# A change to a kernel

A Trainium2 kernel in raw Bass. Each change is traced through the code before it is run; then its result is given, and at the end why.

## The inputs

From the reference program:

~~~python
kernel_name = 'mk_adj_preln_d1_adj_512_981dc4'
_drawn_inputs = setup_inputs
def setup_inputs(seed: int = 0):
    np.random.seed(seed)
    _w = jnp.asarray
    def _rec_inputs():
        import jax
        import jax.numpy as jnp
        _gk = jax.random.key(seed)
        x = 7.22e-05 + 1 * jax.random.normal(jax.random.fold_in(_gk, 1), (16, 1024, 512), jnp.float32)
        _a = jax.random.bernoulli(jax.random.fold_in(_gk, 2), 0.00390625, (16, 1024, 1024))
        _a = jnp.logical_or(_a, jnp.swapaxes(_a, -1, -2))
        _a = jnp.logical_or(_a, jnp.eye(1024, dtype=bool))
        _af = _a.astype(jnp.float32)
        _af = _af * jax.random.uniform(jax.random.fold_in(_gk, 3), (16, 1024, 1024), jnp.float32, 0.05, 1)
        adj = _af
        return x, adj
    x, adj = _rec_inputs()
    def _L0_gnn_setup():
        import jax, jax.numpy as jnp
        import numpy as np
        B, N, D = (8, 2048, 512)
        key = jax.random.key(seed)
        ks = jax.random.split(key, 8)
        scale = 0.5 / np.sqrt(D)
        x = jax.random.normal(ks[0], (B, N, D), dtype=jnp.float32)
        adj = jax.random.uniform(ks[1], (B, N, N), dtype=jnp.float32)
        Wq_w = jax.random.normal(ks[2], (D, D), dtype=jnp.float32) * scale
        Wk_w = jax.random.normal(ks[3], (D, D), dtype=jnp.float32) * scale
        Wv_w = jax.random.normal(ks[4], (D, D), dtype=jnp.float32) * scale
        Wq_b = jnp.zeros((D,), dtype=jnp.float32)
        Wk_b = jnp.zeros((D,), dtype=jnp.float32)
        Wv_b = jnp.zeros((D,), dtype=jnp.float32)
        return {'x': x, 'adj': adj, 'Wq_w': Wq_w, 'Wq_b': Wq_b, 'Wk_w': Wk_w, 'Wk_b': Wk_b, 'Wv_w': Wv_w, 'Wv_b': Wv_b}
    _L0_gnn_all = _L0_gnn_setup()
    _L0_gnn_in = {k: v for k, v in _L0_gnn_all.items() if k in ('Wq_w', 'Wq_b', 'Wk_w', 'Wk_b', 'Wv_w', 'Wv_b', )}
    del _L0_gnn_all
    return {
        "x": x,
        "adj": adj,
        "L0_gnn_Wq_w": _L0_gnn_in["Wq_w"],
        "L0_gnn_Wq_b": _L0_gnn_in["Wq_b"],
        "L0_gnn_Wk_w": _L0_gnn_in["Wk_w"],
        "L0_gnn_Wk_b": _L0_gnn_in["Wk_b"],
        "L0_gnn_Wv_w": _L0_gnn_in["Wv_w"],
        "L0_gnn_Wv_b": _L0_gnn_in["Wv_b"],
    }
def setup_inputs(seed=0):
    import zlib
    import numpy as np
    out = dict(_drawn_inputs(seed))
    spreads = {'L0_gnn_Wq_b': (0.0, 0.1), 'L0_gnn_Wk_b': (0.0, 0.1), 'L0_gnn_Wv_b': (0.0, 0.1)}
    factors = {}
    for name, (base, spread) in spreads.items():
        noise = np.random.default_rng([zlib.crc32(name.encode()), seed]).standard_normal(out[name].shape)
        drawn = base * np.exp(spread * noise) if base else spread * noise
        out[name] = jnp.asarray(drawn.astype(out[name].dtype))
    for name, factor in factors.items():
        out[name] = (out[name] * factor).astype(out[name].dtype)
    return out
~~~

## The kernel

This version passes the check below. Lines that stand in the diff are not repeated here, as marked.

~~~python
from contextlib import ExitStack
import concourse.bass as bass
from concourse import mybir
def adjacency_attention_kernel(nc, x, adj, wq, bq, wk, bk, wv, bv, out):
    ALU = mybir.AluOpType
    ACT = mybir.ActivationFunctionType
    AX = mybir.AxisListType
    F32 = mybir.dt.float32
    F32R = mybir.dt.float32r
    P = 128
    EPS = 1e-5
    B, N, D = x.shape
    BANK = 512
    TILES = N // P
    CH = D // P
    HALVES = N // BANK
    TPH = TILES // HALVES
    GROUPS = CH * HALVES
    UNITS = HALVES * TILES
    SQ = 32
    QUADS = P // SQ
# ... lines 22 to 32 stand in the diff
    with ExitStack() as ctx:
        def sb(name, shape, dt=F32):
            return ctx.enter_context(nc.sbuf_tensor(name, shape, dt))
        def sem(name):
            return ctx.enter_context(nc.semaphore(name))
        mT_hi = sb("mT_hi", [P, CH, D], F32R)
        mT_lo = sb("mT_lo", [P, CH, D], F32R)
        wvT_hi = sb("wvT_hi", [P, CH, D], F32R)
        wvT_lo = sb("wvT_lo", [P, CH, D], F32R)
        hT_hi = sb("hT_hi", [P, CH, N], F32R)
        hT_lo = sb("hT_lo", [P, CH, N], F32R)
        uT_hi = sb("uT_hi", [P, CH, N], F32R)
        uT_lo = sb("uT_lo", [P, CH, N], F32R)
        v_hi = sb("v_hi", [P, TILES, D], F32R)
# ... lines 47 to 53 stand in the diff
        e_sb = sb("e_sb", [P, 2, BANK])
# ... lines 55 to 80 stand in the diff
        biases_loaded = sem("biases_loaded")
        wv_loaded = sem("wv_loaded")
        bv_loaded = sem("bv_loaded")
        x_loaded = [sem("x_half0_loaded"), sem("x_half1_loaded")]
        adj_loaded = [sem("adj_half0_loaded"), sem("adj_half1_loaded")]
        res_loaded = sem("res_loaded")
        out_stored = sem("out_stored")
        consts_ready = sem("consts_ready")
        rstd_ready = sem("rstd_ready")
        sum_ready = sem("sum_ready")
        res_bv_ready = sem("res_bv_ready")
# ... lines 92 to 98 stand in the diff
        row_sums_done = sem("row_sums_done")
        o_done = sem("o_done")
        w_hi_ready = sem("w_hi_ready")
        wb_ready = sem("wb_ready")
        hT_hi_ready = sem("hT_hi_ready")
        uT_hi_ready = sem("uT_hi_ready")
# ... lines 105 to 117 stand in the diff
        v_lo_ready = sem("v_lo_ready")
        adjT_ready = sem("adjT_ready")
        prob_ready = sem("prob_ready")
        pT_lo_ready = sem("pT_lo_ready")
        sumT_done = sem("sumT_done")
        quad_sum_ready = sem("quad_sum_ready")
        row_inv_ready = sem("row_inv_ready")
        out_ready = sem("out_ready")
# ... lines 126 to 138 stand in the diff
                    sp.dma_start(adj_in[g * SQ:(g + 1) * SQ, keys].rearrange("c (m a) j -> c m a j", m=TPH),
                                 adj_blocks[b, keys, g, queries]).then_inc(adj_loaded[keys], 16)
            def load_res(b, half):
                sp.dma_start(res[:, :, :], x_rows[b, :, half].rearrange("p (m d) -> p m d", d=D)
                             ).then_inc(res_loaded, 16)
            def store_last_tiles():
                rows = out_rows[B - 1, :, HALVES - 1].rearrange("p (m d) -> p m d", d=D)
                for m in range(TPH):
                    sp.wait_ge(out_ready, TILES * B - TPH + m + 1)
                    sp.dma_start(rows[:, m], res[:, m]).then_inc(out_stored, 16)
                sp.wait_ge(out_stored, 16 * (HALVES * B - 1 + TPH))
            def store_out(b, half):
                sp.wait_ge(out_ready, TILES * b + TPH * (half + 1))
                sp.dma_start(out_rows[b, :, half].rearrange("p (m d) -> p m d", d=D), res[:, :, :]
                             ).then_inc(out_stored, 16)
# ... lines 154 to 161 stand in the diff
                        store_out(b, 0)
                        load_res(b, 1)
                    if n < HALVES or following:
                        sp.wait_ge(adjT_ready, UNITS * b + TPH * (n + 1))
                        if n < HALVES:
                            load_adj(b, n + HALVES)
                        else:
                            load_adj(b + 1, n - HALVES)
                if following:
                    store_out(b, 1)
                    load_res(b + 1, 0)
                else:
                    store_last_tiles()
            for c in range(CH):
                rows = slice(c * P, (c + 1) * P)
                sp.dma_start(wk_in[:, c], wk[rows, :]).then_inc(wqk_loaded[c], 16)
                sp.dma_start(wq_in[:, c], wq[rows, :]).then_inc(wqk_loaded[c], 16)
            sp.wait_ge(wb_done, 1)
            load_adj(0, 0)
            load_adj(0, 1)
            sp.wait_ge(wvT_done, CH)
            load_res(0, 0)
            with sp.Fori(0, B - 1) as b:
                graph(b, True)
            graph(B - 1, False)
        @block.gpsimd
        def _(pool):
            def reciprocal_std(b):
                pool.wait_ge(var_ready, b + 1)
                pool.tensor_tensor(rstd[:, :], var_eps[:, :], minus_half[:, :], ALU.pow).then_inc(rstd_ready, 1)
            def graph(b, following):
                for half in range(HALVES):
                    for i in range(TILES):
                        u = half * TILES + i
                        if i >= 2:
                            pool.wait_ge(sum_ready, summed(b, u - 1))
                        if u == TILES + 1:
                            pool.wait_ge(sumT_done, HALVES * b + 1)
                        if i >= 1:
                            before = prob[:, (u - 1) % RING] if i == 1 else prob_sum[:, :]
                            pool.wait_ge(prob_ready, UNITS * b + u + 1)
                            pool.tensor_tensor(prob_sum[:, :], before, prob[:, u % RING], ALU.add
                                               ).then_inc(sum_ready, 1)
                        if 2 <= i < 2 + TPH:
                            m = i - 2
                            if m == 0:
# ... lines 208 to 219 stand in the diff
            for a in range(QUADS):
# ... lines 221 to 227 stand in the diff
                graph(b, True)
            graph(B - 1, False)
# ... lines 230 to 238 stand in the diff
                    act.wait_ge(v_done, TILES * b + i + 1)
                    act.activation(v_hi[:, i], work[:, V_BANK[i]], ACT.Copy).then_inc(v_hi_ready, 1)
                for g in range(GROUPS):
                    act.wait_ge(uT_done, GROUPS * b + g + 1)
                    half, c = divmod(g, CH)
                    act.activation(uT_hi[:, c, half * BANK:(half + 1) * BANK], work[:, U_BANK[g]], ACT.Identity,
                                   bias=a_col[:, c:c + 1]).then_inc(uT_hi_ready, 1)
                act.wait_ge(s_ready, b + 1)
                for u in range(UNITS):
                    i = u % TILES
                    if u >= 2:
                        act.wait_ge(prob_ready, UNITS * b + u - 1)
                    act.wait_ge(scores_done, UNITS * b + u + 1)
                    act.activation(e_sb[:, u % 2], work[:, u % 2], ACT.Exp, bias=s_col[:, i:i + 1]
# ... lines 253 to 268 stand in the diff
            act.wait_ge(mT_done, 1)
# ... lines 270 to 276 stand in the diff
                act.wait_ge(wvT_done, c + 1)
                act.activation(wvT_hi[:, c], o_ps[:, WV_BANK[c]], ACT.Copy).then_inc(w_hi_ready, 1)
            for g in range(GROUPS):
                hidden_hi(0, g)
            act.wait_ge(wb_ready, 1)
            with act.Fori(0, B - 1) as b:
                graph(b, True)
# ... lines 284 to 320 stand in the diff
                if m == 0:
                    dve.wait_ge(adj_loaded[keys], 16 * QUADS * (HALVES * b + queries + 1))
                if u >= RING:
                    dve.wait_ge(sum_ready, summed(b, u - RING))
                    dve.wait_ge(pT_lo_ready, UNITS * b + u - RING + 1)
                dve.transpose(prob[:, u % RING].rearrange("p (n c) -> p n c", c=SQ),
                              adj_in[:, keys].rearrange("p n (r m) -> p n r m", m=TPH)[:, :, :, m]
# ... lines 328 to 341 stand in the diff
                    last = dve.reciprocal(row_inv[rows, half * TPH:(half + 1) * TPH], sums[rows, :, a])
                last.then_inc(row_inv_ready, 1)
                dve.wait_ge(row_inv_ready, HALVES * b + half + 1)
                for m in range(TPH):
                    n = half * TPH + m
                    dve.wait_ge(res_bv_ready, TILES * b + n + 1)
                    dve.wait_ge(o_done, TILES * b + n + 1)
                    dve.scalar_tensor_tensor(out=res[:, m], in0=o_ps[:, m], scalar=row_inv[:, n:n + 1],
                                             in1=res[:, m], op0=ALU.mult, op1=ALU.add).then_inc(out_ready, 1)
            def graph(b, following):
                for i in range(TILES):
# ... lines 353 to 358 stand in the diff
                    cols = slice(half * BANK, (half + 1) * BANK)
                    dve.scalar_tensor_tensor(out=uT_lo[:, c, cols], in0=work[:, U_BANK[g]],
                                             scalar=a_col[:, c:c + 1], in1=uT_hi[:, c, cols].bitcast(F32),
# ... lines 362 to 367 stand in the diff
                    dve.tensor_tensor(prob[:, u % RING], e_sb[:, u % 2], prob[:, u % RING], ALU.mult
# ... lines 369 to 434 stand in the diff
        @block.tensor
        def _(pe):
            def product(out_ps, lhs_hi, lhs_lo, rhs_hi, rhs_lo, first, last):
# ... lines 438 to 449 stand in the diff
                else:
                    pe.wait_ge(exp_ready, UNITS * b + u - 1)
                half, i = divmod(u, TILES)
                if u == TPH:
                    pe.wait_ge(uT_lo_ready, GROUPS * b + GROUPS)
                keys = slice(i * P, (i + 1) * P)
                queries = slice(half * BANK, (half + 1) * BANK)
                for c in range(CH):
                    last = product(work[:, u % 2], uT_hi[:, c, keys], uT_lo[:, c, keys],
                                   hT_hi[:, c, queries], hT_lo[:, c, queries], c == 0, c == CH - 1)
# ... lines 460 to 466 stand in the diff
                half, i = divmod(u, TILES)
                pe.wait_ge(pT_lo_ready, UNITS * b + u + 1)
                for m in range(TPH):
                    if half and i == 0:
                        pe.wait_ge(out_ready, TILES * b + m + 1)
                    last = product(o_ps[:, m], pT_hi[:, u % RING, m * P:(m + 1) * P],
                                   pT_lo[:, u % RING, m * P:(m + 1) * P],
                                   v_hi[:, i], v_lo[:, i], i == 0, i == TILES - 1)
                    if i == TILES - 1:
# ... lines 476 to 486 stand in the diff
                        last = product(work[:, V_BANK[i]], hT_hi[:, c, rows], hT_lo[:, c, rows],
                                       wvT_hi[:, c], wvT_lo[:, c], c == 0, c == CH - 1)
                    last.then_inc(v_done, 1)
                for g in range(GROUPS):
                    half, c_out = divmod(g, CH)
                    if g < 4:
                        pe.wait_ge(v_lo_ready, TILES * b + TILES - 3 + g)
                    else:
                        pe.wait_ge(uT_lo_ready, GROUPS * b + g - 3)
                    cols = slice(half * BANK, (half + 1) * BANK)
                    outs = slice(c_out * P, (c_out + 1) * P)
                    for c in range(CH):
# ... lines 499 to 556 stand in the diff
_INS = ['x', 'adj', 'L0_gnn_Wq_w', 'L0_gnn_Wq_b', 'L0_gnn_Wk_w', 'L0_gnn_Wk_b', 'L0_gnn_Wv_w', 'L0_gnn_Wv_b']
def kernel(**inputs):
    import numpy as _np
    import concourse.bacc as _bacc
    from concourse import mybir as _mybir
    from concourse.bass_utils import run_bass_kernel_spmd as _run
    nc = _bacc.Bacc("TRN2", target_bir_lowering=False, num_devices=1)
    arrays, args = {}, []
    for name in _INS:
        a = _np.ascontiguousarray(inputs[name])
        arrays[f"in_{name}_dram"] = a
        args.append(nc.dram_tensor(f"in_{name}_dram", a.shape, _mybir.dt.from_np(a.dtype), kind="ExternalInput").ap())
    shape = tuple(inputs['x'].shape)
    args.append(nc.dram_tensor("out_0_dram", shape, _mybir.dt.float32, kind="ExternalOutput").ap())
    adjacency_attention_kernel(nc, *args)
    r = _run(nc, [arrays], core_ids=[0])
    return r.results[0]["out_0_dram"]
~~~

## The check

Each version is built for the chip and then run in the instruction-level simulator with its race detector on. The run must end, and the outputs must be finite and agree with the reference within bounds. A version can fail by a data race, a semaphore race, a deadlock, NaN or inf, wrong values, a read of memory that it has not written, or a refusal by the build. The simulator fills memory that was never written with NaN and refuses most reads of bytes that still belong to an earlier tile.

## Change 1, to the kernel above

~~~diff
--- before.py
+++ after.py
@@ -22,11 +22,14 @@
     RING = 4
     LAG = 3
     assert D == BANK and HALVES == 2 and TPH == CH == QUADS == 4 and B % 2 == 0
-    H_BANK = [(0, 1, 3)[g % 3] for g in range(GROUPS)]
+    BLOCKS = TILES * QUADS
+    BPH = BLOCKS // HALVES
     U_BANK = [(3, 0, 1, 2)[g % 4] for g in range(GROUPS)]
     V_BANK = U_BANK
     SUM_BANK = 2
+    MEAN_AT, VAR_AT = 64, 128
     WV_BANK = (2, 3, 0, 1)
+    x_blocks = x.rearrange("b (M a c m) (g j) -> b M g c m a j", M=HALVES, a=QUADS, m=TPH, g=QUADS)
     x_rows = x.rearrange("b (M p m) d -> b p M (m d)", p=P, m=TPH)
     out_rows = out.rearrange("b (M p m) d -> b p M (m d)", p=P, m=TPH)
     adj_blocks = adj.rearrange("b (Q a c m) (K g j) -> b K g Q c m a j", Q=HALVES, a=QUADS, m=TPH, K=HALVES, g=QUADS)
@@ -47,7 +50,7 @@
         v_lo = sb("v_lo", [P, TILES, D], F32R)
         pT_hi = sb("pT_hi", [P, RING, BANK], F32R)
         pT_lo = sb("pT_lo", [P, RING, BANK], F32R)
-        xn = sb("xn", [P, TILES, D])
+        xn = sb("xn", [P, BLOCKS, P])
         res = sb("res", [P, TPH, D])
         adj_in = sb("adj_in", [P, HALVES, TILES * QUADS // 2, P])
         prob = sb("prob", [P, RING, BANK])
@@ -55,26 +58,33 @@
         prob_sum = sb("prob_sum", [P, BANK])
         ident = sb("ident", [P, P])
         fold = sb("fold", [P, P])
-        c_rep = sb("c_rep", [P, D])
+        c_block = sb("c_block", [P, P])
         bv_rep = sb("bv_rep", [P, D])
-        products = sb("products", [P, D])
+        spare = sb("spare", [P, BANK])
         a_col = sb("a_col", [P, CH])
         bqk = sb("bqk", [P, 1])
         bq_col = sb("bq_col", [P, CH])
         bk_col = sb("bk_col", [P, CH])
-        stats = sb("stats", [P, TILES, 6])
-        mean_var = sb("mean_var", [P, TILES, 2])
-        var_eps = sb("var_eps", [P, TILES])
-        minus_half = sb("minus_half", [P, TILES])
-        rstd = sb("rstd", [P, TILES])
-        s_raw = sb("s_raw", [P, TILES])
+        stats = sb("stats", [P, BLOCKS, 2, 3])
+        means, squares = stats[:, :, :, 1], stats[:, :, :, 2]
+        block_sum = sb("block_sum", [P, BLOCKS])
+        mean = sb("mean", [P, BLOCKS])
+        dev = sb("dev", [P, BLOCKS, 2])
+        dev_sq = sb("dev_sq", [P, BLOCKS, 2])
+        var_eps = sb("var_eps", [P, BLOCKS])
+        minus_half = sb("minus_half", [P, BLOCKS])
+        rstd = sb("rstd", [P, BLOCKS])
+        s_block = sb("s_block", [P, BLOCKS])
         s_col = sb("s_col", [P, TILES])
         quad_sum = sb("quad_sum", [P, TILES * QUADS // 2])
         row_inv = sb("row_inv", [P, TILES])
         wk_in = adj_in[:, 0].rearrange("p (c e) q -> p c (e q)", c=CH)
         wq_in = adj_in[:, 1].rearrange("p (c e) q -> p c (e q)", c=CH)
         wv_in = res
-        bq_rep = e_sb[:, 0].rearrange("p (c q) -> p c q", c=CH)
+        wk_bq = e_sb[:, 0]
+        wq_bk = e_sb[:, 1]
+        ones = prob[:, RING - 1, 0:P]
+        bq_bk = block_sum
         work = ctx.enter_context(nc.psum_tensor("work", [P, 4, BANK], F32))
         o_ps = ctx.enter_context(nc.psum_tensor("o_ps", [P, TPH, BANK], F32))
         wqk_loaded = [sem(f"wqk{c}_loaded") for c in range(CH)]
@@ -92,7 +102,9 @@
         mT_done = sem("mT_done")
         wb_done = sem("wb_done")
         wvT_done = sem("wvT_done")
-        hT_done = sem("hT_done")
+        mean_done = sem("mean_done")
+        var_done = sem("var_done")
+        s_done = sem("s_done")
         uT_done = sem("uT_done")
         v_done = sem("v_done")
         scores_done = sem("scores_done")
@@ -105,13 +117,16 @@
         v_hi_ready = sem("v_hi_ready")
         exp_ready = sem("exp_ready")
         pT_hi_ready = sem("pT_hi_ready")
-        bq_rep_ready = sem("bq_rep_ready")
+        y_ready = sem("y_ready")
         w_lo_ready = sem("w_lo_ready")
         stats_done = sem("stats_done")
-        mean_var_done = sem("mean_var_done")
+        mean_sum_ready = sem("mean_sum_ready")
+        var_step_done = sem("var_step_done")
+        var_sum_ready = sem("var_sum_ready")
         var_ready = sem("var_ready")
         xn_ready = sem("xn_ready")
-        s_raw_done = sem("s_raw_done")
+        xnT_ready = sem("xnT_ready")
+        s_block_ready = sem("s_block_ready")
         s_ready = sem("s_ready")
         hT_lo_ready = sem("hT_lo_ready")
         uT_lo_ready = sem("uT_lo_ready")
@@ -126,13 +141,19 @@
         def summed(b, u):
             half, i = divmod(u, TILES)
             return (TILES - 1) * (HALVES * b + half) + max(i, 1)
+        def xnT(b, g):
+            if g < CH and not (isinstance(b, int) and b == 0):
+                return spare[:, :]
+            return prob[:, g % RING]
         block = ctx.enter_context(nc.Block())
         @block.sync
         def _(sp):
             def load_x(b):
                 for half in range(HALVES):
-                    sp.dma_start(xn[:, half * TPH:(half + 1) * TPH], x_rows[b, :, half]
-                                 .rearrange("p (m d) -> p m d", d=D)).then_inc(x_loaded[half], 16)
+                    for g in range(QUADS):
+                        sp.dma_start(xn[g * SQ:(g + 1) * SQ, half * BPH:(half + 1) * BPH]
+                                     .rearrange("c (m a) j -> c m a j", m=TPH),
+                                     x_blocks[b, half, g]).then_inc(x_loaded[half], 16)
             def load_adj(b, n):
                 queries, keys = divmod(n, HALVES)
                 for g in range(QUADS):
@@ -154,8 +175,8 @@
                 sp.wait_ge(out_stored, 16 * HALVES * b + 16 * (half + 1))
             def graph(b, following):
                 if following:
-                    sp.wait_ge(hT_done, GROUPS * b + GROUPS)
-                    sp.wait_ge(s_raw_done, TILES * b + TILES)
+                    sp.wait_ge(xnT_ready, GROUPS * b + GROUPS)
+                    sp.wait_ge(s_block_ready, BLOCKS * b + BLOCKS)
                     load_x(b + 1)
                 for n in range(2 * HALVES):
                     if n == HALVES + 1:
@@ -208,12 +229,13 @@
                                 pool.wait_ge(res_loaded, 16 * HALVES * b + 16 * (half + 1))
                             pool.tensor_tensor(res[:, m], res[:, m], bv_rep[:, :], ALU.add
                                                ).then_inc(res_bv_ready, 1)
-                        if following and u == TPH + 3:
+                        if following and u == TILES:
                             reciprocal_std(b + 1)
             pool.memset(ident[:, :], 0.0).then_inc(consts_ready, 1)
             pool.memset(minus_half[:, :], -0.5).then_inc(consts_ready, 1)
             pool.memset(fold[:, :], 0.0).then_inc(consts_ready, 1)
-            pool.wait_ge(consts_ready, 3)
+            pool.memset(ones, 1.0).then_inc(consts_ready, 1)
+            pool.wait_ge(consts_ready, 4)
             pool.affine_select(out=ident[:, :], in_=ident[:, :], compare_op=ALU.not_equal, fill=1.0,
                                base=0, pattern=[[-1, P]], channel_multiplier=1).then_inc(consts_ready, 1)
             fold_blocks = fold[:, :].rearrange("p (a r) -> p a r", r=SQ)
@@ -221,7 +243,7 @@
                 pool.affine_select(out=fold_blocks, in_=fold_blocks, compare_op=ALU.not_equal, fill=1.0,
                                    base=-a * SQ, pattern=[[0, QUADS], [-1, SQ]], channel_multiplier=1
                                    ).then_inc(consts_ready, 1)
-                pool.wait_ge(consts_ready, 5 + a)
+                pool.wait_ge(consts_ready, 6 + a)
             reciprocal_std(0)
             pool.wait_ge(bv_loaded, 16)
             with pool.Fori(0, B - 1) as b:
@@ -230,9 +252,9 @@
         @block.scalar
         def _(act):
             def hidden_hi(b, g):
-                act.wait_ge(hT_done, GROUPS * b + g + 1)
+                act.wait_ge(xnT_ready, GROUPS * b + g + 1)
                 half, c = divmod(g, CH)
-                act.activation(hT_hi[:, c, half * BANK:(half + 1) * BANK], work[:, H_BANK[g]], ACT.Relu
+                act.activation(hT_hi[:, c, half * BANK:(half + 1) * BANK], xnT(b, g), ACT.Relu
                                ).then_inc(hT_hi_ready, 1)
             def graph(b, following):
                 for i in range(TILES):
@@ -253,16 +275,20 @@
                                    ).then_inc(exp_ready, 1)
                     act.wait_ge(prob_ready, UNITS * b + u + 1)
                     act.activation(pT_hi[:, u % RING], prob[:, u % RING], ACT.Copy).then_inc(pT_hi_ready, 1)
+                    if following and u >= UNITS - CH:
+                        hidden_hi(b + 1, u - (UNITS - CH))
                 if following:
-                    for g in range(GROUPS):
+                    for g in range(CH, GROUPS):
                         hidden_hi(b + 1, g)
             act.dma_start(bk_col[:, :], bk.rearrange("(c p) -> p c", p=P), allow_slow_non_contiguous=True
                           ).then_inc(biases_loaded, 16)
             act.dma_start(bq_col[:, :], bq.rearrange("(c p) -> p c", p=P), allow_slow_non_contiguous=True
                           ).then_inc(biases_loaded, 16)
             for half in range(HALVES):
-                act.dma_start(xn[:, half * TPH:(half + 1) * TPH],
-                              x_rows[0, :, half].rearrange("p (m d) -> p m d", d=D)).then_inc(x_loaded[half], 16)
+                for g in range(QUADS):
+                    act.dma_start(xn[g * SQ:(g + 1) * SQ, half * BPH:(half + 1) * BPH]
+                                  .rearrange("c (m a) j -> c m a j", m=TPH),
+                                  x_blocks[0, half, g]).then_inc(x_loaded[half], 16)
             act.dma_start(wv_in[:, :, :], wv.rearrange("(c p) d -> p c d", p=P)).then_inc(wv_loaded, 16)
             act.dma_start(bv_rep[:, :], bv.rearrange("(a d) -> a d", a=1).partition_broadcast(P)
                           ).then_inc(bv_loaded, 16)
@@ -270,7 +296,9 @@
             for c in range(CH):
                 act.activation(mT_hi[:, c], work[:, c], ACT.Copy).then_inc(w_hi_ready, 1)
             act.wait_ge(wb_done, 1)
-            act.activation(c_rep[:, :], o_ps[:, 0], ACT.Copy)
+            for g in range(QUADS):
+                rows = slice(g * SQ, (g + 1) * SQ)
+                act.activation(c_block[rows, :], o_ps[rows, 0, g * P:(g + 1) * P], ACT.Copy)
             act.activation(a_col[:, :], o_ps[:, 1, 0:CH], ACT.Copy)
             act.activation(bqk[:, :], o_ps[:, 1, CH:CH + 1], ACT.Copy).then_inc(wb_ready, 1)
             for c in range(CH):
@@ -284,37 +312,77 @@
             graph(B - 1, False)
         @block.vector
         def _(dve):
-            def row_stats(tiles):
-                for i in tiles:
-                    dve.bn_stats(stats[:, i], xn[:, i]).then_inc(stats_done, 1)
-            def mean_and_variance(tiles):
-                for i in tiles:
-                    dve.bn_aggr(mean_var[:, i], stats[:, i]).then_inc(mean_var_done, 1)
-            def variance(b):
-                dve.wait_ge(mean_var_done, TILES * b + TILES)
-                dve.tensor_scalar(var_eps[:, :], mean_var[:, :, 1], EPS, None, ALU.add).then_inc(var_ready, 1)
-            def normalise(tiles):
-                for i in tiles:
-                    dve.tensor_scalar(xn[:, i], xn[:, i], mean_var[:, i, 0:1], rstd[:, i:i + 1],
+            def row_stats(blocks):
+                for n in blocks:
+                    dve.bn_stats(stats[:, n], xn[:, n]).then_inc(stats_done, 1)
+            def mean_sums(b):
+                dve.wait_ge(stats_done, BLOCKS * b + BLOCKS)
+                dve.reduce_sum(block_sum[:, :], means, axis=AX.X).then_inc(mean_sum_ready, 1)
+            def deviations(b, bank):
+                step = [4 * b]
+                def then_wait(ins):
+                    step[0] = step[0] + 1
+                    ins.then_inc(var_step_done, 1)
+                    dve.wait_ge(var_step_done, step[0])
+                parts = 2 * QUADS
+                dve.wait_ge(mean_done, b + 1)
+                then_wait(dve.tensor_scalar(mean[:, :], bank[:, MEAN_AT:MEAN_AT + BLOCKS], 1.0 / parts, None, ALU.mult))
+                then_wait(dve.tensor_tensor(dev[:, :, :], means, mean[:, :].unsqueeze(2).broadcast_to([P, BLOCKS, 2]),
+                                            ALU.subtract))
+                then_wait(dve.scalar_tensor_tensor(out=dev_sq[:, :, :], in0=dev[:, :, :], scalar=float(D // parts),
+                                                   in1=dev[:, :, :], op0=ALU.mult, op1=ALU.mult))
+                then_wait(dve.tensor_tensor(dev_sq[:, :, :], dev_sq[:, :, :], squares, ALU.add))
+                dve.reduce_sum(block_sum[:, :], dev_sq[:, :, :], axis=AX.X).then_inc(var_sum_ready, 1)
+            def variance(b, bank):
+                dve.wait_ge(var_done, b + 1)
+                dve.tensor_scalar(var_eps[:, :], bank[:, VAR_AT:VAR_AT + BLOCKS], 1.0 / D, EPS, ALU.mult, ALU.add
+                                  ).then_inc(var_ready, 1)
+            def normalise(blocks):
+                for n in blocks:
+                    dve.tensor_scalar(xn[:, n], xn[:, n], mean[:, n:n + 1], rstd[:, n:n + 1],
                                       ALU.subtract, ALU.mult).then_inc(xn_ready, 1)
-            def key_terms(b, tiles):
-                for i in tiles:
-                    dve.wait_ge(xn_ready, TILES * b + i + 1)
-                    if not (isinstance(b, int) and b == i == 0):
-                        dve.wait_ge(s_raw_done, TILES * b + i)
-                    dve.scalar_tensor_tensor(out=products[:, :], in0=xn[:, i], scalar=0.0, in1=c_rep[:, :],
-                                             op0=ALU.max, op1=ALU.mult, accum_out=s_raw[:, i:i + 1]
-                                             ).then_inc(s_raw_done, 1)
+            def key_terms(b, blocks):
+                for n in blocks:
+                    if n == 0:
+                        dve.wait_ge(xn_ready, BLOCKS * b + BLOCKS)
+                    else:
+                        dve.wait_ge(s_block_ready, BLOCKS * b + n)
+                    dve.scalar_tensor_tensor(out=spare[:, 0:P], in0=xn[:, n], scalar=0.0, in1=c_block[:, :],
+                                             op0=ALU.max, op1=ALU.mult, accum_out=s_block[:, n:n + 1]
+                                             ).then_inc(s_block_ready, 1)
             def key_bias(b):
-                dve.wait_ge(s_raw_done, TILES * b + TILES)
-                dve.tensor_scalar(s_col[:, :], s_raw[:, :], bqk[:, 0:1], None, ALU.add).then_inc(s_ready, 1)
+                dve.wait_ge(s_done, b + 1)
+                sums = o_ps[:, 0, 0:BLOCKS].rearrange("p (i a) -> p i a", a=QUADS)
+                for a in range(QUADS):
+                    rows = slice(a * SQ, (a + 1) * SQ)
+                    last = dve.tensor_scalar(s_col[rows, :], sums[rows, :, a], bqk[rows, 0:1], None, ALU.add)
+                last.then_inc(s_ready, 1)
+            def transpose_xn(b, g):
+                half, c = divmod(g, CH)
+                dve.wait_ge(xn_ready, BLOCKS * b + BPH * (half + 1))
+                first = isinstance(b, int) and b == 0
+                if (g >= 1 and not first) or g >= RING:
+                    dve.wait_ge(hT_lo_ready, GROUPS * b + (g if g < CH else g - RING + 1))
+                if g >= CH and not first:
+                    dve.wait_ge(sum_ready, summed(b - 1, UNITS - RING + g % RING))
+                    dve.wait_ge(pT_lo_ready, UNITS * b - RING + g % RING + 1)
+                blocks = xn[:, half * BPH:(half + 1) * BPH].rearrange("p n (r e) -> p n r e", e=CH)
+                dve.transpose(xnT(b, g).rearrange("p (n c) -> p n c", c=SQ), blocks[:, :, :, c]
+                              ).then_inc(xnT_ready, 1)
             def hidden_lo(b, g):
                 dve.wait_ge(hT_hi_ready, GROUPS * b + g + 1)
                 half, c = divmod(g, CH)
                 cols = slice(half * BANK, (half + 1) * BANK)
-                dve.scalar_tensor_tensor(out=hT_lo[:, c, cols], in0=work[:, H_BANK[g]], scalar=0.0,
+                dve.scalar_tensor_tensor(out=hT_lo[:, c, cols], in0=xnT(b, g), scalar=0.0,
                                          in1=hT_hi[:, c, cols].bitcast(F32), op0=ALU.max, op1=ALU.subtract
                                          ).then_inc(hT_lo_ready, 1)
+            def hidden_half(b, half):
+                groups = range(half * CH, (half + 1) * CH)
+                transpose_xn(b, groups[0])
+                for g in groups:
+                    if g + 1 in groups:
+                        transpose_xn(b, g + 1)
+                    hidden_lo(b, g)
             def transpose_adj(b, u):
                 queries, i = divmod(u, TILES)
                 keys, m = divmod(i, TPH)
@@ -328,14 +396,14 @@
                               ).then_inc(adjT_ready, 1)
             def quadrant_sums(b, half):
                 dve.wait_ge(sum_ready, summed(b, TILES * (half + 1) - 1))
-                dve.transpose(products[:, :].rearrange("p (n c) -> p n c", c=SQ),
+                dve.transpose(spare[:, :].rearrange("p (n c) -> p n c", c=SQ),
                               prob_sum[:, :].rearrange("p (n r) -> p n r", r=SQ)).then_inc(sumT_done, 1)
                 dve.wait_ge(sumT_done, HALVES * b + half + 1)
-                dve.reduce_sum(quad_sum[:, :], products[:, :].rearrange("p (n c) -> p n c", c=SQ), axis=AX.X
+                dve.reduce_sum(quad_sum[:, :], spare[:, :].rearrange("p (n c) -> p n c", c=SQ), axis=AX.X
                                ).then_inc(quad_sum_ready, 1)
             def results(b, half):
                 dve.wait_ge(row_sums_done, HALVES * b + half + 1)
-                sums = work[:, SUM_BANK, half * BANK // 2:half * BANK // 2 + TPH * QUADS].rearrange(
+                sums = work[:, SUM_BANK, half * TPH * QUADS:(half + 1) * TPH * QUADS].rearrange(
                     "p (m a) -> p m a", a=QUADS)
                 for a in range(QUADS):
                     rows = slice(a * SQ, (a + 1) * SQ)
@@ -353,6 +421,7 @@
                     dve.wait_ge(v_hi_ready, TILES * b + i + 1)
                     dve.tensor_tensor(v_lo[:, i], work[:, V_BANK[i]], v_hi[:, i].bitcast(F32),
                                       ALU.subtract).then_inc(v_lo_ready, 1)
+                    key_terms(b, range(i * QUADS, (i + 1) * QUADS))
                 for g in range(GROUPS):
                     dve.wait_ge(uT_hi_ready, GROUPS * b + g + 1)
                     half, c = divmod(g, CH)
@@ -362,6 +431,8 @@
                                              op0=ALU.add, op1=ALU.subtract).then_inc(uT_lo_ready, 1)
                     if g < 2:
                         transpose_adj(b, g)
+                    if g == CH:
+                        key_bias(b)
                 for u in range(UNITS):
                     dve.wait_ge(exp_ready, UNITS * b + u + 1)
                     dve.wait_ge(adjT_ready, UNITS * b + u + 1)
@@ -369,66 +440,77 @@
                                       ).then_inc(prob_ready, 1)
                     if u + 2 < UNITS:
                         transpose_adj(b, u + 2)
-                    aggregated = following and 2 <= u <= TILES // 2 + 1
-                    if aggregated:
-                        dve.wait_ge(stats_done, TILES * (b + 1) + 2 * u - 2)
-                    if following and u == TILES:
+                    if following and u >= UNITS - CH:
+                        transpose_xn(b + 1, u - (UNITS - CH))
+                    if following and u == TILES + 1:
                         dve.wait_ge(rstd_ready, b + 2)
                     dve.wait_ge(pT_hi_ready, UNITS * b + u + 1)
                     dve.tensor_tensor(pT_lo[:, u % RING], prob[:, u % RING], pT_hi[:, u % RING].bitcast(F32),
                                       ALU.subtract).then_inc(pT_lo_ready, 1)
                     if following:
-                        if aggregated:
-                            mean_and_variance([2 * u - 4, 2 * u - 3])
-                        if u in (1, TPH // 2 + 1):
-                            dve.wait_ge(x_loaded[u // 2], 16 * b + 32)
-                        if 1 <= u <= TILES // 2:
-                            row_stats([2 * u - 2, 2 * u - 1])
-                        if u == TILES // 2 + 1:
-                            variance(b + 1)
-                        if u in (TILES, TILES + 1):
-                            normalise(range((u - TILES) * TPH, (u - TILES + 1) * TPH))
-                        if TILES + LAG <= u < TILES + LAG + 4:
-                            key_terms(b + 1, [2 * (u - TILES - LAG), 2 * (u - TILES - LAG) + 1])
+                        if u in (0, 2):
+                            dve.wait_ge(x_loaded[u // 2], 16 * QUADS * b + 2 * 16 * QUADS)
+                        if u < 4:
+                            row_stats(range(u * TILES, (u + 1) * TILES))
+                        if u == 4:
+                            mean_sums(b + 1)
+                        if u == 6:
+                            deviations(b + 1, work[:, SUM_BANK])
+                        if u == 7:
+                            variance(b + 1, work[:, SUM_BANK])
+                        if TILES + 1 <= u < TILES + 5:
+                            normalise(range((u - TILES - 1) * TILES, (u - TILES) * TILES))
+                        if u >= UNITS - CH:
+                            hidden_lo(b + 1, u - (UNITS - CH))
                     if u == TILES:
                         quadrant_sums(b, 0)
                     if u == TILES + LAG - 1:
                         results(b, 0)
                 if following:
-                    for g in range(3):
-                        hidden_lo(b + 1, g)
-                    dve.wait_ge(s_raw_done, TILES * (b + 1) + TILES)
+                    dve.wait_ge(hT_lo_ready, GROUPS * (b + 1) + CH)
                 quadrant_sums(b, 1)
                 if following:
-                    for g in range(3, GROUPS):
-                        hidden_lo(b + 1, g)
-                    key_bias(b + 1)
+                    hidden_half(b + 1, 1)
                 results(b, 1)
             dve.wait_ge(biases_loaded, 32)
-            for c in range(CH):
-                last = dve.tensor_copy(bq_rep[:, c], bq_col[:, c:c + 1].broadcast_to([P, P]))
-            last.then_inc(bq_rep_ready, 1)
+            dve.tensor_tensor(spare[:, 0:CH], bq_col[:, :], bk_col[:, :], ALU.mult).then_inc(y_ready, 1)
+            dve.wait_ge(y_ready, 1)
+            dve.reduce_sum(bq_bk[:, 0:1], spare[:, 0:CH], axis=AX.X).then_inc(y_ready, 1)
+            def weighted_rows(chunks):
+                for c in chunks:
+                    dve.wait_ge(wqk_loaded[c], 32)
+                    for n, (y, w, col) in enumerate(((wk_bq, wk_in, bq_col), (wq_bk, wq_in, bk_col))):
+                        if c == 0:
+                            last = dve.tensor_scalar(y, w[:, c], col[:, c:c + 1], None, ALU.mult)
+                        else:
+                            dve.wait_ge(y_ready, 2 * c + n + 1)
+                            last = dve.scalar_tensor_tensor(out=y, in0=w[:, c], scalar=col[:, c:c + 1], in1=y,
+                                                            op0=ALU.mult, op1=ALU.add)
+                        last.then_inc(y_ready, 1)
+            weighted_rows([0, 1])
             for half in range(HALVES):
-                dve.wait_ge(x_loaded[half], 16)
-                row_stats(range(half * TPH, (half + 1) * TPH))
-            dve.wait_ge(stats_done, TILES)
-            mean_and_variance(range(TILES))
-            variance(0)
+                dve.wait_ge(x_loaded[half], 16 * QUADS)
+                row_stats(range(half * BPH, (half + 1) * BPH))
+            weighted_rows([2, 3])
+            dve.wait_ge(wb_done, 1)
+            mean_sums(0)
+            deviations(0, o_ps[:, 1])
             for c in range(CH):
                 dve.wait_ge(w_hi_ready, c + 1)
                 dve.tensor_tensor(mT_lo[:, c], work[:, c], mT_hi[:, c].bitcast(F32), ALU.subtract
                                   ).then_inc(w_lo_ready, 1)
+                if c == 1:
+                    variance(0, o_ps[:, 1])
             dve.wait_ge(rstd_ready, 1)
-            normalise(range(TILES))
+            normalise(range(BPH))
+            hidden_half(0, 0)
             for c in range(CH):
                 dve.wait_ge(w_hi_ready, CH + c + 1)
                 dve.tensor_tensor(wvT_lo[:, c], o_ps[:, WV_BANK[c]], wvT_hi[:, c].bitcast(F32), ALU.subtract
                                   ).then_inc(w_lo_ready, 1)
-            for g in range(GROUPS):
-                hidden_lo(0, g)
+            normalise(range(BPH, BLOCKS))
+            hidden_half(0, 1)
             dve.wait_ge(wb_ready, 1)
-            key_terms(0, range(TILES))
-            key_bias(0)
             with dve.Fori(0, B - 1) as b:
                 graph(b, True)
             graph(B - 1, False)
@@ -438,12 +520,14 @@
                 pe.matmul(out_ps, lhs_hi, rhs_hi, start=first, stop=False)
                 pe.matmul(out_ps, lhs_hi, rhs_lo, start=False, stop=False)
                 return pe.matmul(out_ps, lhs_lo, rhs_hi, start=False, stop=last)
-            def hidden(b, g):
-                half, c = divmod(g, CH)
-                for n in range(TPH):
-                    last = pe.transpose(work[:, H_BANK[g], n * P:(n + 1) * P],
-                                        xn[:, half * TPH + n, c * P:(c + 1) * P], ident[:, :])
-                last.then_inc(hT_done, 1)
+            def fold_blocks(out_ps):
+                return pe.matmul(out_ps, fold[:, :], block_sum[:, :], start=True, stop=True)
+            def fold_means(b, bank):
+                pe.wait_ge(mean_sum_ready, b + 1)
+                fold_blocks(bank[:, MEAN_AT:MEAN_AT + BLOCKS]).then_inc(mean_done, 1)
+            def fold_variances(b, bank):
+                pe.wait_ge(var_sum_ready, b + 1)
+                fold_blocks(bank[:, VAR_AT:VAR_AT + BLOCKS]).then_inc(var_done, 1)
             def scores(b, u):
                 if u < 2:
                     pe.wait_ge(uT_lo_ready, GROUPS * b + U_BANK.index(u, 4) + 1)
@@ -460,7 +544,7 @@
                 last.then_inc(scores_done, 1)
             def row_sums(b, half):
                 pe.wait_ge(quad_sum_ready, HALVES * b + half + 1)
-                at = half * BANK // 2
+                at = half * TPH * QUADS
                 pe.matmul(work[:, SUM_BANK, at:at + TPH * QUADS], fold[:, :], quad_sum[:, :],
                           start=True, stop=True).then_inc(row_sums_done, 1)
             def weighted_sum(b, u):
@@ -476,11 +560,11 @@
                         last.then_inc(o_done, 1)
             def graph(b, following):
                 for i in range(TILES):
-                    if i < 3:
-                        pe.wait_ge(hT_lo_ready, GROUPS * b + GROUPS - 2 + i)
-                    elif i == 3:
+                    if i % TPH == 0:
+                        pe.wait_ge(hT_lo_ready, GROUPS * b + CH * (i // TPH + 1))
+                    if i == 3:
                         pe.wait_ge(v_lo_ready, TILES * b + 1)
-                    else:
+                    elif i >= 4:
                         pe.wait_ge(v_lo_ready, TILES * b + i - 3)
                     rows = slice(i * P, (i + 1) * P)
                     for c in range(CH):
@@ -499,58 +583,51 @@
                         last = product(work[:, U_BANK[g]], mT_hi[:, c, outs], mT_lo[:, c, outs],
                                        hT_hi[:, c, cols], hT_lo[:, c, cols], c == 0, c == CH - 1)
                     last.then_inc(uT_done, 1)
+                    if g == 2:
+                        pe.wait_ge(s_block_ready, BLOCKS * b + BLOCKS)
+                        pe.matmul(o_ps[:, 0, 0:BLOCKS], fold[:, :], s_block[:, :], start=True, stop=True
+                                  ).then_inc(s_done, 1)
                 for u in range(UNITS):
                     scores(b, u)
+                    if following and u == 5:
+                        fold_means(b + 1, work[:, SUM_BANK])
+                    if following and u == 7:
+                        fold_variances(b + 1, work[:, SUM_BANK])
                     if u == TILES + 2:
                         row_sums(b, 0)
                     if u >= LAG:
                         weighted_sum(b, u - LAG)
-                if following:
-                    pe.wait_ge(xn_ready, TILES * (b + 1) + TILES)
-                for g in range(GROUPS):
-                    if following:
-                        if g < 2:
-                            pe.wait_ge(exp_ready, UNITS * b + UNITS - 1 + g)
-                        elif g >= 3:
-                            pe.wait_ge(hT_lo_ready, GROUPS * (b + 1) + g - 2)
-                        hidden(b + 1, g)
-                    if g in (2, 5):
-                        weighted_sum(b, UNITS - LAG + g // 3)
+                weighted_sum(b, UNITS - 3)
+                weighted_sum(b, UNITS - 2)
                 row_sums(b, 1)
                 weighted_sum(b, UNITS - 1)
             for c in range(CH):
                 pe.wait_ge(wqk_loaded[c], 32)
-                for c_in in range(CH):
-                    last = pe.matmul(work[:, c_in], wk_in[:, c, c_in * P:(c_in + 1) * P], wq_in[:, c],
+                for e in range(CH):
+                    last = pe.matmul(work[:, e], wk_in[:, c].rearrange("o (p e) -> o e p", e=CH)[:, e],
+                                     wq_in[:, c].rearrange("o (p e) -> o e p", e=CH),
                                      start=(c == 0), stop=(c == CH - 1))
-                if c == CH - 1:
-                    last.then_inc(mT_done, 1)
-                if c == 0:
-                    pe.wait_ge(bq_rep_ready, 1)
-                pe.matmul(o_ps[:, 0], bq_rep[:, c], wk_in[:, c], start=(c == 0), stop=(c == CH - 1))
-            for c_out in range(CH):
+            last.then_inc(mT_done, 1)
+            pe.wait_ge(consts_ready, 9)
+            pe.wait_ge(y_ready, 2 * CH + 2)
+            pe.matmul(o_ps[:, 0], ones, wk_bq, start=True, stop=True)
+            for e in range(CH):
+                pe.matmul(o_ps[:, 1, e:e + 1], wq_bk.rearrange("o (p e) -> o e p", e=CH)[:, e], ones[:, 0:1],
+                          start=True, stop=True)
+            pe.matmul(o_ps[:, 1, CH:CH + 1], ones, bq_bk[:, 0:1], start=True, stop=True).then_inc(wb_done, 1)
+            pe.wait_ge(wv_loaded, 16)
+            for e in range(CH):
+                if e == 1:
+                    pe.wait_ge(wb_ready, 1)
+                    fold_means(0, o_ps[:, 1])
+                if e == 2:
+                    fold_variances(0, o_ps[:, 1])
+                    pe.wait_ge(var_ready, 1)
                 for c in range(CH):
-                    pe.matmul(o_ps[:, 1, c_out:c_out + 1], wq_in[:, c, c_out * P:(c_out + 1) * P],
-                              bk_col[:, c:c + 1], start=(c == 0), stop=(c == CH - 1))
-            for c in range(CH):
-                last = pe.matmul(o_ps[:, 1, CH:CH + 1], bq_rep[:, c], bk_col[:, c:c + 1],
-                                 start=(c == 0), stop=(c == CH - 1))
-            last.then_inc(wb_done, 1)
-            pe.wait_ge(wv_loaded, 16)
-            pe.wait_ge(consts_ready, 8)
-            for c_in in range(CH):
-                if c_in == 2:
-                    pe.wait_ge(wb_ready, 1)
-                for c in range(CH):
-                    last = pe.transpose(o_ps[:, WV_BANK[c_in], c * P:(c + 1) * P],
-                                        wv_in[:, c, c_in * P:(c_in + 1) * P], ident[:, :])
+                    last = pe.transpose(o_ps[:, WV_BANK[e], c * P:(c + 1) * P],
+                                        wv_in[:, c].rearrange("o (p e) -> o e p", e=CH)[:, e], ident[:, :])
                 last.then_inc(wvT_done, 1)
-            pe.wait_ge(w_lo_ready, CH)
-            pe.wait_ge(xn_ready, TILES)
-            for g in range(GROUPS):
-                if g >= 3:
-                    pe.wait_ge(hT_lo_ready, g - 2)
-                hidden(0, g)
+            pe.wait_ge(w_lo_ready, 2 * CH)
             with pe.Fori(0, B - 1) as b:
                 graph(b, True)
             graph(B - 1, False)
~~~

### Trace

Constants: TILES=8, CH=4, HALVES=2, TPH=4, GROUPS=8, UNITS=16, RING=4, BLOCKS=32, BPH=16.

1. Hunks in order.
- Constants: `H_BANK` goes; `BLOCKS`, `MEAN_AT`=64, `VAR_AT`=128, `x_blocks` come.
- Buffers: `xn` becomes [P,32,128]; new `c_block`, `spare`, `block_sum`, `mean`, `dev`, `dev_sq`, `s_block`; aliases `wk_bq`, `wq_bk` in `e_sb`, `ones` in `prob[:,3,0:128]`, `bq_bk` in `block_sum`.
- Semaphores: `hT_done` goes; `mean_done`, `var_done`, `s_done`, `y_ready`, `xnT_ready`, `s_block_ready` and others come.
- `xnT(b,g)`: `spare` for g<4 when b>0, else `prob[:, g%4]`.
- SP: four loads per half; new waits before `load_x`.
- Pool: `reciprocal_std` at u=8; `ones` memset; `consts_ready` counts.
- ACT: `hidden_hi` reads `xnT`; `c_block` copies.
- DVE: block statistics, `transpose_xn`, `key_terms`, `key_bias`, new prologue.
- PE: fold matmuls replace transposes; `at` becomes 0/16; prologue products are permuted.

2. Counts. `x_loaded`: 4×16=64 per half per graph; the wait `64b+128` covers graph b+1. `consts_ready`: 4 memsets, ident 5, fold 6..9; PE waits 9. `y_ready`: 2+8=10=`2*CH+2`; the chain wait `2*c+n+1` for c=1,n=0 is 3, the c=0 write of `wk_bq`. All agree.

3. Is `ones` overwritten while PE reads it? `transpose_xn(0,3)` writes `prob[:,3]` after DVE's `wait_ge(wb_done, 1)`, and `wb_done` sits on the last `ones` matmul. The Trainium skill, "TensorE: Matmul & The Clock Gate", states that matmuls end in program order. The same wait frees `block_sum` for `mean_sums(0)`.

4. Prologue PSUM, `o_ps` bank 1. ACT reads it until `wb_ready`; `fold_means(0)` follows `wait_ge(wb_ready, 1)`. DVE reads the means after `mean_done`; `fold_variances` waits `var_sum_ready`, which follows those reads. The e=3 transposes into bank 1 follow `wait_ge(var_ready, 1)`. After `var_sum_ready`, `variance(0)` needs only `w_hi_ready` 2 and `var_done`, so no cycle forms.

5. `spare` in the tail of graph b. At u=12, `transpose_xn(b+1,0)` has g=0 and no `hT_lo_ready` wait. Earlier users of `spare`:
- `key_terms(b)`: `key_bias` waits `s_done`, which PE raises after `s_block_ready` 32b+32.
- The `reduce_sum` of `quadrant_sums(b,0)` at u=8: `results(b,0)` at u=10 waits `row_sums_done`, behind `quad_sum_ready`.
For g=1..3 the wait `8(b+1)+g` is `hidden_lo(g-1)`, itself behind ACT's read. `quadrant_sums(b,1)` follows `hT_lo_ready` 8(b+1)+4. `key_terms(b+1)` follows `results(b,1)`. Every reuse has its wait.

6. `hT_hi`, `hT_lo` overwritten at u=12..15. ACT writes half-0 columns of `hT_hi` after `scores_done` u+1≥13; `scores` reads half-0 columns only for u<8, and V and U are earlier. Half-1 columns are written after `scores_done` 16. DVE's `hT_lo` writes follow `exp_ready`, hence the same scores.

7. `prob` slots for g≥4. g=4, slot 0: waits `summed(b,12)`=14b+11, Pool's add of unit 12, and `pT_lo_ready` 16b+13. g=7: `summed(b,15)`=14b+14, `pT_lo_ready` 16b+16. Later `transpose_adj(b+1,0..3)` follows `v_hi_ready` for i=7, behind PE's `hT_lo_ready` 8(b+1)+8 at i=4. For b=0, g=4 waits `hT_lo_ready` 1, the reader of slot 0.

8. `work` bank 2 in the main loop. U group 7 uses bank 2; `fold_means` at u=5 follows `uT_lo_ready` 8b+8 at u=4. Sequence: PE u=5 write, DVE u=6 read, PE u=7 write (after `var_sum_ready`), DVE u=7 read, PE u=10 `row_sums` (needs `quad_sum_ready` from DVE u=8), DVE u=10 read. Is the `variance` read complete before `row_sums`? The `sumT_done` wait covers a later DVE instruction; the Trainium skill, "PSUM — Partial Sum Buffer", gives VectorE a strict FIFO queue, and engine-attached increments fire on completion. No cycle: DVE u=6 needs `exp_ready` 7 only, PE u=7 then waits on it. DVE's `variance` needs `var_done`, which comes after `scores(7)`.

9. Banks in the V phase, where the old `hT_lo_ready` waits for i=0..2 went. V_BANK=(3,0,1,2,...). i=1 writes bank 0, last read by exp(14): PE's `weighted_sum(b,15)` waited `pT_lo_ready` 16b+16, behind exp(15). That also covers bank 1. i=3 writes bank 2, last read by `results(b,1)`: `v_lo_ready` 8(b+1)+1 comes from a DVE instruction after it. For b=0 `w_lo_ready` 8 frees `work`.

10. `o_ps` bank 0 for `s_done`. PE writes at g=2, after `s_block_ready`, which follows `results(b-1,1)` on DVE. `key_bias` reads at g=4, after the `uT_lo` increment of g=4. `weighted_sum(b,0)` writes at u=3 after `pT_lo_ready` 16b+1, a later DVE instruction. `s_col` is rewritten in graph b, after `v_hi_ready`, behind all of ACT's exps of b-1.

11. `rstd`: Pool runs `reciprocal_std` at u=8; `var_ready` comes from DVE u=7, which needs no Pool step of u≥8. DVE waits at u=9, normalises at u=9..12. `transpose_xn(b+1,0)` at u=12 needs `xn_ready` +16, reached at u=10. `load_x(b+1)` waits on `key_terms(b)` and all eight transposes; DVE u=0 waits for it without a cycle.

12. Same-engine neighbours. `mean_sums` overwrites `block_sum` after `variance` of the previous graph waited `var_done`. In `deviations`, the final `reduce_sum` follows `mean_done`. The `then_wait` values run 4b+1..4b+4. `normalise` writes `xn` after `stats_done`. The prologue write of `spare[:,0:4]` is read under `y_ready` 1; the weighted-row waits reach 3 and beyond before reuse.

13. Values. Token = 512M+128a+4c+m, feature = 128g+j; partition 32g+c, block (m,a), column j. `fold` sums partitions equal mod 32, giving the four feature quadrants. Eight means of 64 elements are averaged; variance = (Σ64·dev²+squares)/512, correct if `stats[...,1]` is the mean and `[...,2]` the summed squares; the Trainium skill does not say. The 32×32 transpose yields partition 32g+r holding feature 128g+4r+c=4p+c, column (m,a,c). The weights use `(p e)` with e=4, the same order; `mT` columns are (e,p). Tile (M,m) has position 32a+c, matching `x_rows` token 4p+m. `s_col` picks block (i,a) for quadrant a; `c_block` takes natural feature chunk g. `a_col[p,e]` is feature 4p+e.

14. Legality and space. `xn` keeps 16 KiB; `c_rep` shrinks by 1.5 KiB; the new small tensors add about 2 KiB. `key_bias` pairs a PSUM tensor with an SBUF pointer scalar on the same rows. Each new DVE instruction has at most one PSUM tensor. The strided moving operand `o e p` is 512 columns, one bank. The strided `bn_stats` views rest on builder behaviour that the printed lines do not show.

15. No step reaches a failure. The riskiest new access is `transpose_xn(b+1,0)` into `spare` without an `hT_lo_ready` wait, closed by `dve.wait_ge(row_sums_done, ...)` in `results(b,0)`; next is bank 2, closed through `quad_sum_ready`. The open points are the `bn_stats` layout and the fp32 rounding of the rearranged sums. The forecast is a pass.

Verdict before the run: it passes the check (chance of passing: 66 in 100).

### Result

The version passed the check.

## Why change 1 passed

A near version failed with a data race:

~~~text
PsumBankConflict: PSUM bank conflict (core 0): PE WRITE(o_ps) and the earlier Activation READ(o_ps) both use PSUM bank 5, partitions 0-31, and nothing orders them: the earlier instruction is Activation instruction #22 and engine PE is only synchronized with Activation instructions through #0.
Prior Instruction I-504 : ACT Activation out=[dt.float32@bqk_set:[[1, 128], [1, 1]]] in=[dt.float32@o_ps_set+516:[[2048, 128], [1, 1]], 0, 1, 0] func=ActivationFunctionType.Copy  update:S[wb_ready]++1
[cut]
~~~

From that version to this one:

~~~diff
--- before.py
+++ after.py
@@ -619,8 +619,8 @@
             for e in range(CH):
                 if e == 1:
+                    pe.wait_ge(wb_ready, 1)
                     fold_means(0, o_ps[:, 1])
                 if e == 2:
                     fold_variances(0, o_ps[:, 1])
-                    pe.wait_ge(wb_ready, 1)
                     pe.wait_ge(var_ready, 1)
                 for c in range(CH):
~~~

The change puts the fold of the block means for graph 0 into `o_ps[:, 1]`, the bank that ACT is still emptying after `wb_done`. ACT copies `a_col` from `o_ps[:, 1, 0:CH]` and `bqk` from `o_ps[:, 1, CH:CH + 1]`, and the `bqk` copy raises `wb_ready`. The line that orders them is `pe.wait_ge(wb_ready, 1)` in front of `fold_means(0, o_ps[:, 1])` at `e == 1`.

The near version had that wait at `e == 2`, after both folds. `fold_means` then waited only on `mean_sum_ready`, which DVE raises after `wb_done` and `stats_done`, with no tie to ACT's copies. The message names I-504, the `bqk` copy with `wb_ready`++, reading `o_ps_set+516`: 512 + 4, column 4 of `o_ps[:, 1]`. `work` holds four banks, so this is bank 5. The PE instruction is cut from the message. In the near version the only PE writes to that bank between `wb_done` and the wait on `wb_ready` are the two folds; the first is the `fold_means` matmul, which writes columns 64 to 95.

The columns are disjoint, and that does not help. The Trainium skill, "PSUM — Partial Sum Buffer", states that two engines on one bank and quadrant collide even at different addresses, and the message applies the same rule. Neither version was run on a chip.

The trace in hindsight. Step 4 decided it: it named ACT's reads of `o_ps` bank 1 and closed them with `wait_ge(wb_ready, 1)` before `fold_means(0)`. No step's conclusion is found false. In step 8, "`exp_ready` 7 only" is too narrow: DVE at u=6 also waits on `mean_done`, `pT_hi_ready`, `adj_loaded` and `sum_ready`. None of these needs PE's step u=7, so there is still no cycle. Steps 13 and 14 left the `bn_stats` layout and its strided views open. The pass settles these for the build and the simulator, together with the rounding of the rearranged sums; on a chip they are not run.

To carry over. When a new matmul writes spare columns of a PSUM bank that already holds other results, check that the wait for every ACT or DVE reader of that bank stands before the first such matmul; disjoint columns in one bank and quadrant still collide.
